# A change to a kernel

A Trainium2 kernel in Tile. Each change is traced through the code before it is run; then its result is given, and at the end why.

## The inputs

From the reference program:

~~~python
kernel_name = 'mk_seq_postln_d1_jaxref_r8_c759ae'
_drawn_inputs = setup_inputs
def setup_inputs(seed: int=0):
    np.random.seed(seed)
    _w = jnp.asarray
    def _L0_attn_setup():
        import jax, jax.numpy as jnp
        import numpy as np
        D_MODEL = 128
        N_HEADS = 16
        WINDOW = 32
        SEQ = 512
        BATCH = 1
        NEG_INF = -1e+30
        key = jax.random.key(seed)
        ks = jax.random.split(key, 5)
        scale = 0.02
        inp = {'x': jax.random.normal(ks[0], (BATCH, SEQ, D_MODEL), jnp.float32)}
        for i, name in enumerate(['Wq', 'Wk', 'Wv', 'Wo']):
            inp[name] = jax.random.normal(ks[1 + i], (D_MODEL, D_MODEL), jnp.float32) * scale
        for name in ['bq', 'bk', 'bv', 'bo']:
            inp[name] = jnp.zeros((D_MODEL,), jnp.float32)
        return inp
    _L0_attn_in = _L0_attn_setup()
    def _L0_ffn_setup():
        import jax, jax.numpy as jnp
        import numpy as np
        B, S, D, E, F, TOP_K = (4, 256, 128, 8, 512, 2)
        key = jax.random.key(seed)
        k0, k1, k2, k3 = jax.random.split(key, 4)
        init = lambda k, shape, fan: (jax.random.normal(k, shape, jnp.float32) / np.sqrt(fan)).astype(jnp.float32)
        return {'x': jax.random.normal(k0, (B, S, D), jnp.float32), 'gate_w': init(k1, (D, E), D), 'w1': init(k2, (E, D, F), D), 'b1': jnp.zeros((E, F), jnp.float32), 'w2': init(k3, (E, F, D), F), 'b2': jnp.zeros((E, D), jnp.float32)}
    _L0_ffn_in = _L0_ffn_setup()
    _d = {'L0_attn_x': _L0_attn_in['x'], 'L0_attn_Wq': _L0_attn_in['Wq'], 'L0_attn_bq': _L0_attn_in['bq'], 'L0_attn_Wk': _L0_attn_in['Wk'], 'L0_attn_bk': _L0_attn_in['bk'], 'L0_attn_Wv': _L0_attn_in['Wv'], 'L0_attn_bv': _L0_attn_in['bv'], 'L0_attn_Wo': _L0_attn_in['Wo'], 'L0_attn_bo': _L0_attn_in['bo'], 'L0_ffn_gate_w': _L0_ffn_in['gate_w'], 'L0_ffn_w1': _L0_ffn_in['w1'], 'L0_ffn_b1': _L0_ffn_in['b1'], 'L0_ffn_w2': _L0_ffn_in['w2'], 'L0_ffn_b2': _L0_ffn_in['b2']}
    _x0 = _d['L0_attn_x']
    _d['L0_attn_x'] = jax.random.normal(jax.random.fold_in(jax.random.key(seed), 1), (32, 256, 128), dtype=_x0.dtype)
    del _x0
    return _d
def setup_inputs(seed=0):
    import zlib
    import numpy as np
    out = dict(_drawn_inputs(seed))
    spreads = {'L0_attn_bq': (0.0, 0.8),
     'L0_attn_bk': (0.0, 0.8),
     'L0_attn_bv': (0.0, 0.1),
     'L0_attn_bo': (0.0, 0.1),
     'L0_ffn_b1': (0.0, 0.1),
     'L0_ffn_b2': (0.0, 0.1)}
    factors = {'L0_attn_Wq': 7.801, 'L0_attn_Wk': 7.443}
    for name, (base, spread) in spreads.items():
        noise = np.random.default_rng([zlib.crc32(name.encode()), seed]).standard_normal(out[name].shape)
        drawn = base * np.exp(spread * noise) if base else spread * noise
        out[name] = jnp.asarray(drawn.astype(out[name].dtype))
    for name, factor in factors.items():
        out[name] = (out[name] * factor).astype(out[name].dtype)
    return out
~~~

## The kernel

This version passes the check below. Parts that the changes do not touch are left out, as marked.

~~~python
# ... lines 1 to 3 stand in the diff
import concourse.tile as tile
from concourse import mybir
from concourse.bass import ts
from concourse.masks import make_identity
from concourse._compat import with_exitstack
F32 = mybir.dt.float32
# ... lines 10 to 15 stand in the diff
AX = mybir.AxisListType
PSUM = bass.MemoryType.PSUM
P = 128
TB = 512
NT = TB // P
W = 32
NEG = -1.0e30
# ... lines 23 to 83 stand in the diff
    tc: tile.TileContext,
    x: bass.AP,
    Wq: bass.AP,
    bq: bass.AP,
    Wk: bass.AP,
    bk: bass.AP,
    Wv: bass.AP,
    bv: bass.AP,
    Wo: bass.AP,
    bo: bass.AP,
# ... lines 94 to 99 left out
):
    nc = tc.nc
    B, S, D = x.shape
    E, _, F = w1.shape
    H = 16
    HD = D // H
    HG = P // W
    NG = H // HG
    NB = S // W
    NBLK = B * S // TB
    FC = F // P
    DE = D + E
    WC = F + FC * D + FC + D
    SCALE = 1.0 / math.sqrt(HD)
    xf = x.rearrange("b s d -> (b s) d").rearrange("(n j p) d -> n p j d", j=NT, p=P)
    of = out.rearrange("b s d -> (b s) d").rearrange("(n j p) d -> n p j d", j=NT, p=P)
    const = ctx.enter_context(tc.tile_pool(name="const", bufs=1))
    io = ctx.enter_context(tc.tile_pool(name="io", bufs=3))
    p1 = ctx.enter_context(tc.tile_pool(name="p1", bufs=1))
    p2 = ctx.enter_context(tc.tile_pool(name="p2", bufs=2))
    p3 = ctx.enter_context(tc.tile_pool(name="p3", bufs=3))
    small = ctx.enter_context(tc.tile_pool(name="small", bufs=3))
    keep = ctx.enter_context(tc.tile_pool(name="keep", bufs=1))
    wpool = ctx.enter_context(tc.tile_pool(name="wpool", bufs=6))
    dram = ctx.enter_context(tc.tile_pool(name="dram", bufs=1, space=bass.MemoryType.DRAM))
# ... lines 125 to 128 left out
    segs = []
    for n in SEGMENTS:
        R = n * TB // P + 2
        nt = E * R + E
# ... lines 133 to 138 left out
    seg_of = [g for g in segs for _ in range(g["n"])]
    assert len(seg_of) == NBLK
    xt = {}
    def load_x(i):
        xt[i] = io.tile([P, NT, D], F32, tag="x", name=f"x_{i}")
        nc.sync.dma_start(xt[i], xf[i])
    load_x(0)
    NR = E * FC + 4
    rows = const.tile([NR, P], F32, name="rows")
    nc.scalar.dma_start(rows[0 : E * FC, :], b1.rearrange("e (c f) -> (e c) f", f=P))
    for n, src in enumerate((bq, bk, bv, bo)):
# ... lines 150 to 156 left out
    for t, src in ((wq_sb, Wq), (wk_sb, Wk), (wv_sb, Wv), (wog[:, 0:D], Wo), (gate_sb, gate_w)):
        nc.sync.dma_start(t, src)
    wcat = dram.tile([E, P, WC], F32, name="wcat")
# ... lines 160 to 179 left out
    qmask = const.tile([P, HG], F32, name="qmask")
# ... lines 181 to 191 left out
    bq_c, bk_c, bv_c, bo_c = (biases[:, E * FC + n : E * FC + n + 1] for n in range(4))
    bqm = const.tile([P, HG], F32, name="bqm")
# ... lines 194 to 278 left out
    for g in segs:
# ... lines 280 to 282 left out
        base = const.tile([P, E + 1], F32, name=f"base_{g['first']}")
# ... lines 284 to 286 left out
        done = const.tile([1, E + 1], F32, name=f"done_{g['first']}")
        nc.gpsimd.iota(done, pattern=[[g["R"] // 2, E + 1]], base=0, channel_multiplier=0,
                       allow_small_or_imprecise_dtypes=True)
        g["done"] = done
    bank = ps_y.tile([P, 2 * 2 * P], F32, name="bank")
    xT_bank = bank[:, 0 : 2 * P]
    y_bank = bank[:, 2 * P :].rearrange("p (n d) -> p n d", d=D)
    issued = {}
    def apart(engine, dma, others, reason):
        if issued.get(engine) in others:
            engine.nop()
        ins = issued[engine] = dma()
        for o in others:
            tc.declare_no_dep(ins.ins, o.ins, reason=reason)
        return ins
# ... lines 302 to 318 stand in the diff
        nc.tensor.matmul(t[:, 0, :], wq_sb, d["xT"], start=True, stop=True)
        nc.tensor.matmul(t[:, 1, :], wk_sb, d["xT"], start=True, stop=True)
        for j in range(NT):
            nc.tensor.matmul(
                t[:, 2 + j // 2, (j % 2) * DE : (j % 2 + 1) * DE], d["xT"][:, ts(j, P)], wvg,
# ... lines 324 to 346 stand in the diff
    def v_in(i, h):
        nc.sync.dma_start(
            v_bds[i % 2][h * W : (h + 1) * W, :, h * W : (h + 1) * W],
            st[i]["vd"][:, h * W : (h + 1) * W].rearrange("(n k) c -> k n c", k=W),
        )
    def x_bias(i):
        vx = st[i]["vx"]
        xb = p2.tile([P, NT, DE], F32, tag="xb", name=f"xb_{i}")
        nc.gpsimd.tensor_tensor(xb[:, :, 0:D], xt[i], bcast(brow[:, 0:D], 1, NT), ALU.add)
        nc.gpsimd.tensor_tensor(
            xb[:, :, D:DE], vx[:, :, D:DE], bcast(brow[:, D:DE], 1, NT), ALU.add
        )
        st[i]["xb"] = xb
    def scores(i, u):
# ... lines 361 to 368 left out
        for n in range(NB):
            t0 = u * S + n * W
            for g in range(NG):
                rows_g = slice(g * W, (g + 1) * W)
                if n == 0:
                    keys = bcast(d["kT"][rows_g, t0 : t0 + W], 1, 2)
                else:
                    keys = d["kT"][rows_g, t0 - W : t0 + W]
# ... lines 377 to 382 left out
    def greatest(i, u, half):
        d = st[i]
        d["mx", u, half] = small.tile([P, 2 * NB], F32, tag="mx", name=f"mx_{i}_{u}_{half}")
        src = d["s_ps", u][:, 2 * half : 2 * half + 2].rearrange("p g n k -> p (g n) k")
        nc.vector.tensor_reduce(d["mx", u, half], src, AX.X, ALU.max)
    def less_max(i, u, half):
        d = st[i]
        gs = slice(2 * half, 2 * half + 2)
        nc.vector.tensor_tensor(
            d["s", u][:, gs].rearrange("p g n k -> p (g n) k"),
            d["s_ps", u][:, gs].rearrange("p g n k -> p (g n) k"),
            bcast(d["mx", u, half], 2, 2 * W), ALU.subtract,
        )
    def exps(i, u, half):
        s = st[i]["s", u][:, 2 * half : 2 * half + 2].rearrange("p g n k -> p (g n k)")
        nc.scalar.activation(s, s, AF.Exp, scale=SCALE)
    def transposed(i, u, half):
        gs = slice(2 * half, 2 * half + 2)
        if half == 0:
            st[i]["pT", u] = p1.tile([P, NG, NB * 2 * W], F32, tag="pT", name=f"pT_{i}_{u}")
        nc.vector.transpose(
            st[i]["pT", u][:, gs].rearrange("p g k -> p (g k)"),
            st[i]["s", u][:, gs].rearrange("p g n k -> p (g n k)"),
        )
    def weighted(i, u):
        d = st[i]
        a = ps([P, 2, S], f"a_ps_{i}_{u}")
        pT = d["pT", u]
# ... lines 411 to 416 left out
                )
        for n in range(NB):
            v = v_bds[i % 2][:, u * NB + n, :].rearrange("p (c g) -> p g c", g=NG)
            for g in range(NG):
                cols = min(2 * W, S - n * W)
                nc.tensor.matmul(
                    a[g * W : (g + 1) * W, 0, n * W : n * W + cols], v[:, g],
                    pT[:, g, (2 * n + 1) * W : (2 * n + 1) * W + cols],
                    start=False, stop=(n == NB - 1), skip_group_check=True,
                )
# ... lines 427 to 433 stand in the diff
    def scaled(i, u):
        aT = p1.tile([P, S], F32, tag="aT", name=f"aT_{i}_{u}")
        nc.vector.tensor_tensor(aT, st[i]["a", u][:, 0, :], st[i]["r", u], ALU.mult)
        st[i]["aT", u] = aT
    def output(i, u):
        d = st[i]
        t = ps([P, 2, DE], f"o_ps_{i}_{u}")
        for j in range(2):
            nc.tensor.matmul(t[:, j, :], d["aT", u][:, ts(j, P)], wog, start=True, stop=True)
        d["o", u] = t
    def residual(i, u):
# ... lines 445 to 451 stand in the diff
        for j in range(n):
            nc.vector.bn_stats(bn[:, j, :], src[:, j, 0:D])
            nc.vector.bn_aggr(mv[:, j, :], bn[:, j, :])
        return mv
    def root(mv, n, name):
        rstd = small.tile([P, n], F32, tag="rstd", name=f"rstd_{name}")
        nc.gpsimd.tensor_scalar(rstd, mv[:, :, 1], EPS, None, ALU.add)
        nc.gpsimd.tensor_tensor(rstd, rstd, minus_half[:, 0:n], ALU.pow)
        return rstd
    def rooted(i, u):
        st[i]["rstd", u] = root(st[i]["mv", u], 2, f"a{i}_{u}")
    def normed(i, u):
        d = st[i]
        if u == 0:
            d["x1"] = keep.tile([P, NT, D], F32, name=f"x1_{i}")
            d["lg"] = small.tile([P, NT, E], F32, tag="lg", name=f"lg_{i}")
        js = slice(2 * u, 2 * u + 2)
        xr, mv, rstd = d["xr", u], d["mv", u], d["rstd", u]
# ... lines 470 to 480 stand in the diff
        d = st[i]
        full = [P, NT, E]
        lg = d["lg"]
        kk = tiny(i, [P, 2, NT, E], "kk")
        def first_of_greatest(vals, n):
            m = tiny(i, [P, NT], f"m{n}")
            nc.vector.tensor_reduce(m, vals, AX.X, ALU.max)
            k = kk[:, n - 1]
            nc.vector.tensor_tensor(k, vals, bcast(m, 2, E), ALU.is_equal)
# ... lines 490 to 502 left out
        d.update(kk=kk, mb=mb, gap=gap)
    def ranks(i):
        mb = st[i]["mb"]
        r_ps = ps([P, NT + 1, E], f"r_ps_{i}")
        nc.tensor.matmul(
            r_ps[:, 0:NT, :], cnt_w[:, 0, :], mb, start=True, stop=False, skip_group_check=True
        )
        for j in range(NT):
            nc.tensor.matmul(
                r_ps[:, j + 1 : NT + 1, :], cnt_w[:, 1, :], bcast(mb[:, j, :], 1, NT - j),
                start=False, stop=(j == NT - 1), skip_group_check=True,
            )
        st[i]["r_ps"] = r_ps
    def place(i):
# ... lines 517 to 525 left out
        rows = keep.tile([P, 2, NT], I32, name=f"rows_{i}")
# ... lines 527 to 529 left out
    def scatter(i, j, n):
        d, g = st[i], seg_of[i]
        ins = apart(
            nc.gpsimd,
            lambda: nc.gpsimd.indirect_dma_start(
                g["xs"], bass.IndirectOffsetOnAxis(ap=d["rows"][:, n, j : j + 1], axis=0),
                d["x1"][:, j, :], None,
            ),
            g["scatters"] + g["reads"], "rows of their own",
        )
        g["scatters"] = g["scatters"] + [ins]
        d["scattered"] = g["scatters"]
    def share(i):
# ... lines 543 to 552 stand in the diff
        d, g = st[i], seg_of[i]
        rows = P if last else 2 * P
        m = d["m"][last]
        row = [1, E + 1]
        q = tiny(i, row, "q")
        shift = (rows - 1) / (2 * rows)
        nc.vector.tensor_scalar(
            q, g["base"][0:1], 1.0 / rows, shift if last else -shift, ALU.mult, ALU.add
        )
# ... lines 562 to 565 left out
            nc.vector.scalar_tensor_tensor(a, g["done"], -2.0, q, ALU.mult, ALU.add)
        else:
            nc.vector.tensor_tensor(a, q, g["done"], ALU.subtract)
# ... lines 569 to 580 left out
        sel = tiny(i, [1, 2, RMAX], f"sel{int(last)}", I32)
# ... lines 582 to 590 left out
        if last:
            tail = tiny(i, [1, E], "tail", I32)
            nc.vector.tensor_copy(tail, g["base"][0:1, 0:E])
            for e in range(E):
                r = nc.values_load(
                    tail[0:1, e : e + 1], engines=[SP], min_val=0, max_val=(g["nt"] - 1) * P,
                    skip_runtime_bounds_check_because="counts of a segment's tokens bound it",
                )
                ins = apart(
                    nc.sync, lambda: nc.sync.dma_start(g["xs"][bass.ds(r, P), :], zero_t),
                    g["scatters"] + g["reads"], "rows after all tokens of the expert",
                )
                g["scatters"] = g["scatters"] + [ins]
            d["scattered"] = g["scatters"]
        else:
            dn = tiny(i, row, "dn")
            nc.vector.tensor_tensor(dn, a, c, ALU.subtract)
            nc.vector.tensor_scalar(dn, dn, float(m), 0.0, ALU.add, ALU.max)
            nc.vector.tensor_tensor(dn, dn, a, ALU.min)
# ... lines 610 to 651 stand in the diff
        for c in range(2):
            f = ts(2 * half + c, P)
            if p["k"] == 2:
                nc.tensor.matmul(h_ps[:, c, :], p["ws"][0][:, f], p["xT"], start=True, stop=True)
                continue
            for n in range(p["nt"]):
                nc.tensor.matmul(
                    h_ps[:, c, ts(n, P)], p["ws"][n][:, f], p["xT"][:, ts(n, P)],
                    start=True, stop=True,
                )
    def gelu(p, half):
        if half == 0:
            p["h"] = p2.tile([P, FC, 2 * P], F32, tag="h", name=f"h_{p['name']}")
        for c in range(2):
            b = F + FC * D + 2 * half + c
            if p["k"] == 2:
                parts = [(slice(0, 2 * P), p["ws"][0])]
            else:
                parts = [(slice(n * P, (n + 1) * P), p["ws"][n]) for n in range(p["nt"])]
            for cols, w in parts:
                nc.scalar.activation(
                    p["h"][:, 2 * half + c, cols], p["h_ps"][half][:, c, cols], AF.Gelu,
                    bias=w[:, b : b + 1],
                )
    def down(p):
        y_ps = y_bank
        for n in range(p["nt"]):
            for c in range(FC):
                nc.tensor.matmul(
                    y_ps[:, n, :], p["h"][:, c, ts(n, P)],
                    p["ws"][n][:, F + c * D : F + (c + 1) * D],
                    start=(c == 0), stop=(c == FC - 1),
                )
        p["y_ps"] = y_ps
# ... lines 686 to 698 left out
    def stored(p, n):
        g, k = seg_of[p["i"]], p["k"]
        dst = g["ys"].rearrange("(t k p) d -> t p k d", k=k, p=P)[bass.ds(p["ids"][n], 1)]
        ins = apart(
# ... lines 703 to 708 left out
        )
        g["writes"].append(ins)
    def gather(i, j, n):
        d, g = st[i], seg_of[i]
        if (j, n) == (0, 0):
            d["yg"] = p2.tile([P, NT, 2, D], F32, tag="yg", name=f"yg_{i}")
        ins = nc.gpsimd.indirect_dma_start(
            d["yg"][:, j, n, :].bitcast(I32), None, g["ys"],
            bass.IndirectOffsetOnAxis(ap=d["rows"][:, n, j : j + 1], axis=0),
# ... lines 718 to 772 stand in the diff
        n = i - g["first"] + 1
        m = certain(n) - certain(n - 1)
# ... lines 775 to 879 stand in the diff
    "L0_ffn_w2", "L0_ffn_b2",
]
def kernel(**inputs):
    import numpy as _np
    import concourse.bacc as _bacc
    import concourse.tile as _tile
    from concourse import mybir as _mybir
    from concourse.bass_utils import run_bass_kernel_spmd as _run
    nc = _bacc.Bacc("TRN2", target_bir_lowering=False, num_devices=1)
    arrays, args = {}, []
    for name in _INS:
# ... lines 891 to 893 left out
        args.append(nc.dram_tensor(f"in_{name}_dram", a.shape, dt, kind="ExternalInput").ap())
    shape = tuple(inputs["L0_attn_x"].shape)
    args.append(nc.dram_tensor("out_0_dram", shape, _mybir.dt.float32, kind="ExternalOutput").ap())
# ... lines 897 to 900 left out
~~~

## The check

Each version is built for the chip and then run in the instruction-level simulator with its race detector on. The run must end, and the outputs must be finite and agree with the reference within bounds. A version can fail by a data race, a semaphore race, a deadlock, NaN or inf, wrong values, a read of memory that it has not written, or a refusal by the build. The simulator fills memory that was never written with NaN and refuses most reads of bytes that still belong to an earlier tile. Tile gives a tile its slot at its first write; tiles of one tag take their slots in the order in which the code first writes them, while other ready work may be reordered; a deadlock over slots is found when the kernel is built. The race detector takes semaphore waits and drains, with what follows from them, as order. Queue order serves between TensorE's matmuls and transposes, except in the row-tile case below; on another engine it does not order a compute instruction's write after an earlier compute instruction's read, whatever the distance. It also counts as data races, when nothing orders them, two engines on one PSUM bank and 32-partition quadrant, reads included; two matmuls from different row tiles of one tiling mode into one bank and quadrant; and two Pool instructions in which different Q7 cores both read or both write the same 16 partitions, the cores being counted from each operand's start partition. A wait on an engine's compute instruction covers its earlier compute instructions. Most reads of SBUF or PSUM bytes last written under another tensor's name are refused, padding included.

## Change 1, to the kernel above

~~~diff
--- before.py
+++ after.py
@@ -1,3 +1,4 @@
+import heapq
 import math
 from contextlib import ExitStack
 import concourse.bass as bass
@@ -10,6 +11,10 @@
 BF16 = mybir.dt.bfloat16
 I32 = mybir.dt.int32
 SP = mybir.EngineType.SP
+PE = mybir.EngineType.PE
+ACT = mybir.EngineType.Activation
+DVE = mybir.EngineType.DVE
+POOL = mybir.EngineType.Pool
 AFTER = mybir.DependencyInfo(mybir.DependencyClass.Sync, mybir.DependencyReason.DATA)
 AF = mybir.ActivationFunctionType
 ALU = mybir.AluOpType
@@ -23,61 +28,86 @@
 EPS = 1e-5
 RMAX = 21
 SEGMENTS = (8, 5, 3)
-UNIT = 18.27
-WHEN = dict(
-    load_x=-73.35,
-    x_transposed=-24.07,
-    project=-8.8,
-    projected=-7.0,
-    v_out=-4.32,
-    v_in=9.25,
-    x_bias=7.59,
-    scores=-3.61,
-    greatest=(2.5, 2.58),
-    less_max=(3.7, 4.56),
-    exps=(5.77, 6.72),
-    transposed=(7.8, 11.23),
-)
-THEN = dict(
-    weighted=2.24,
-    inverse=4.49,
-    scaled=6.3,
-    output=7.0,
-    residual=8.59,
-    rooted=11.6,
-    normed=13.38,
-    choose=13.5,
-    ranks=13.85,
-    place=15.29,
-    share=15.33,
-)
-SELECT = (-0.75, 8.68)
-SCATTER = (3.79, -2.93, 3.57, 20.66, 24.44, 15.22, 18.18, 15.6)
-GATHER = (2.67, 6.1, 8.85, 3.96, 11.68, 14.76, 14.3, 14.31)
-SLOTS = (5.5, 9.5, 13.42)
-PAIR = dict(
-    fetch=-12.77,
-    rows_transposed=-0.96,
-    up=(0.0, 0.6),
-    gelu=(1.82, 3.71),
-    down=4.4,
-    finish=5.82,
-    stored=(8.2, 7.2),
-)
-READY = 6.0
-AFTER_END = 4.54
-COMBINE = dict(
-    weigh=3.64,
-    summed=3.87,
-    conclude=10.49,
-    put_out=11.38,
-)
+RMAX = 21
+UNIT = 17.0
+DUE = dict(pair=0.0, down=0.0, fetch=-5.0, gather=20.0, scatter=0.0, project=-8.0, final=20.0, select=0.0, choose=0.0, then=0.0)
+SWITCH = 2.0
+ROUND_DUE = 36.0
 ROUND = 1.5 * 2.0**23
 def bcast(ap, axis, n):
     ap = ap.unsqueeze(axis)
     shape = list(ap.shape)
     shape[axis] = n
     return ap.to_broadcast(shape)
+class Plan:
+    LATENCY = {PE: 0.3, ACT: 0.15, DVE: 0.06, POOL: 0.15, SP: 0.05}
+    def __init__(self, **units):
+        self.free = dict(units)
+        self.stages, self.by_key = [], {}
+    def add(self, key, costs, run, needs=(), due=0.0, takes=(), gives=(), table=None, wait=0.0):
+        g = dict(
+            key=key, costs=costs, run=run, needs=list(needs), due=due, takes=takes, gives=gives,
+            table=table, wait=wait, n=len(self.stages), then=[],
+        )
+        self.stages.append(g)
+        self.by_key[key] = g
+    def order(self):
+        for g in self.stages:
+            g["missing"] = len(g["needs"])
+            for k in g["needs"]:
+                self.by_key[k]["then"].append(g)
+        engines = {e: None for g in self.stages for e in g["costs"]}
+        idle, ready = dict.fromkeys(engines, True), {e: [] for e in engines}
+        coming, out, table, count = [], [], None, 0
+        def later(t, what, x):
+            nonlocal count
+            count += 1
+            heapq.heappush(coming, (t, count, what, x))
+        for g in self.stages:
+            if not g["needs"]:
+                later(0.0, "ready", g)
+        while coming:
+            now = coming[0][0]
+            while coming and coming[0][0] <= now:
+                _, _, what, x = heapq.heappop(coming)
+                if what == "idle":
+                    idle[x] = True
+                elif what == "ready":
+                    for e in x["costs"]:
+                        ready[e].append(x)
+                else:
+                    for b in x["gives"]:
+                        self.free[b] += 1
+                    for g in x["then"]:
+                        g["missing"] -= 1
+                        if not g["missing"]:
+                            later(now, "ready", g)
+            for e in engines:
+                if not idle[e]:
+                    continue
+                best = None
+                for g in ready[e]:
+                    if all(self.free[b] >= g["takes"].count(b) for b in g["takes"]):
+                        at = g["due"] + SWITCH * (e is ACT and g["table"] not in (None, table))
+                        if best is None or (at, g["n"]) < best[0]:
+                            best = (at, g["n"]), g
+                if best is None:
+                    continue
+                g = best[1]
+                for o in g["costs"]:
+                    ready[o].remove(g)
+                for b in g["takes"]:
+                    self.free[b] -= 1
+                cost = g["costs"][e]
+                if e is ACT and g["table"] not in (None, table):
+                    cost, table = cost + 1.28, g["table"]
+                out.append((now, g, e))
+                idle[e] = False
+                later(now + cost, "idle", e)
+                later(now + cost + self.LATENCY[e] + g["wait"], "end", g)
+        stuck = {g["key"]: g["takes"] for r in ready.values() for g in r}
+        assert len(out) == len(self.stages), (stuck, self.free)
+        return out
 @with_exitstack
 def attention_moe_kernel(
     ctx: ExitStack,
@@ -302,17 +332,17 @@
     def after(ins, others, reason):
         for o in others:
             tc.add_manual_dep(ins.ins, o.ins.name, AFTER, reason=reason)
-    events = []
-    def at(t, f, *args):
-        events.append((t, len(events), f, args))
+    def copy(engine, out, in_):
+        nc.scalar.copy(out, in_) if engine is ACT else nc.vector.tensor_copy(out, in_)
     st = [dict() for _ in range(NBLK)]
     def x_transposed(i):
         t = ps([P, TB], f"x_ps_{i}")
         for j in range(NT):
             nc.tensor.transpose(t[:, ts(j, P)], xt[i][:, j, :], idn)
-        xT = p1.tile([P, TB], F32, tag="xT", name=f"xT_{i}")
-        nc.scalar.copy(xT, t)
-        st[i]["xT"] = xT
+        st[i]["x_ps"] = t
+    def x_copied(i, engine):
+        st[i]["xT"] = p1.tile([P, TB], F32, tag="xT", name=f"xT_{i}")
+        copy(engine, st[i]["xT"], st[i]["x_ps"])
     def project(i):
         d = st[i]
         t = ps_s.tile([P, NG, TB], F32, tag="s", name=f"qkv_ps_{i}")
@@ -324,23 +354,30 @@
                 start=True, stop=True,
             )
         d["qkv"] = t
-    def projected(i):
-        d = st[i]
-        t = d["qkv"]
-        q_bd = p1.tile([P, TB // W, HG, W], F32, tag="q_bd", name=f"q_bd_{i}")
-        for h in range(HG):
-            nc.scalar.activation(
-                q_bd[:, :, h, :], t[:, 0, :].rearrange("p (n q) -> p n q", q=W), AF.Identity,
-                bias=bqm[:, h : h + 1], scale=qmask[:, h : h + 1],
-            )
-        kT = p1.tile([P, TB], F32, tag="kT", name=f"kT_{i}")
-        nc.vector.tensor_scalar(kT, t[:, 1, :], bk_c, None, ALU.add)
-        vx = p1.tile([P, NT, DE], F32, tag="vx", name=f"vx_{i}")
-        nc.scalar.copy(
-            vx.rearrange("p (a b) c -> p a b c", b=2),
-            t[:, 2:4, 0 : 2 * DE].rearrange("p a (b c) -> p a b c", c=DE),
-        )
-        d.update(q_bd=q_bd, kT=kT, vx=vx)
+    def q_spread(i, h, engine):
+        d = st[i]
+        if "q_bd" not in d:
+            d["q_bd"] = p1.tile([P, TB // W, HG, W], F32, tag="q_bd", name=f"q_bd_{i}")
+        out = d["q_bd"][:, :, h, :]
+        in_ = d["qkv"][:, 0, :].rearrange("p (n q) -> p n q", q=W)
+        bias, scale = bqm[:, h : h + 1], qmask[:, h : h + 1]
+        if engine is ACT:
+            nc.scalar.activation(out, in_, AF.Identity, bias=bias, scale=scale)
+        else:
+            nc.vector.tensor_scalar(out, in_, scale, bias, ALU.mult, ALU.add)
+    def k_biased(i, engine):
+        kT = st[i]["kT"] = p1.tile([P, TB], F32, tag="kT", name=f"kT_{i}")
+        in_ = st[i]["qkv"][:, 1, :]
+        if engine is ACT:
+            nc.scalar.activation(kT, in_, AF.Identity, bias=bk_c)
+        else:
+            nc.vector.tensor_scalar(kT, in_, bk_c, None, ALU.add)
+    def v_copied(i, engine):
+        vx = st[i]["vx"] = p1.tile([P, NT, DE], F32, tag="vx", name=f"vx_{i}")
+        copy(
+            engine, vx.rearrange("p (a b) c -> p a b c", b=2),
+            st[i]["qkv"][:, 2:4, 0 : 2 * DE].rearrange("p a (b c) -> p a b c", c=DE),
+        )
     def v_out(i):
         vd = st[i]["vd"] = dram.tile([TB, D], F32, name=f"vd_{i}")
         nc.sync.dma_start(vd.rearrange("(j p) c -> p j c", p=P), st[i]["vx"][:, :, 0:D])
@@ -427,7 +464,6 @@
         d["a", u] = a
     def inverse(i, u):
         r = p2.tile([P, S], F32, tag="r", name=f"r_{i}_{u}")
-        nc.scalar.preload_act_table_set("natural_log_exp_and_others")
         nc.scalar.activation(r, st[i]["a", u][:, 1, :], AF.Ln)
         nc.scalar.activation(r, r, AF.Exp, scale=-1.0)
         st[i]["r", u] = r
@@ -445,7 +481,9 @@
         d = st[i]
         xr = p2.tile([P, 2, DE], F32, tag="xr", name=f"xr_{i}_{u}")
         nc.vector.tensor_tensor(xr, d["o", u], d["xb"][:, 2 * u : 2 * u + 2], ALU.add)
-        d["xr", u], d["mv", u] = xr, moments(xr, 2, f"a{i}_{u}")
+        d["xr", u] = xr
+    def measured(i, u):
+        st[i]["mv", u] = moments(st[i]["xr", u], 2, f"a{i}_{u}")
     def moments(src, n, name):
         bn = small.tile([P, n, 6], F32, tag="bn", name=f"bn_{name}")
         mv = small.tile([P, n, 2], F32, tag="mv", name=f"mv_{name}")
@@ -470,11 +508,20 @@
         nmr = small.tile([P, 2], F32, tag="nmr", name=f"nmr_{i}_{u}")
         nc.vector.scalar_tensor_tensor(nmr, mv[:, :, 0], -1.0, rstd, ALU.mult, ALU.mult)
         nc.vector.tensor_tensor(d["lg"][:, js, :], xr[:, :, D:DE], bcast(rstd, 2, E), ALU.mult)
+        d["nmr", u] = nmr
+    def applied(i, u, engine):
+        d = st[i]
+        xr, mv, rstd, nmr = (d[k, u] for k in ("xr", "mv", "rstd", "nmr"))
         for j in range(2):
-            nc.scalar.activation(
-                d["x1"][:, 2 * u + j, :], xr[:, j, 0:D], AF.Identity,
-                bias=nmr[:, j : j + 1], scale=rstd[:, j : j + 1],
-            )
+            out, in_ = d["x1"][:, 2 * u + j, :], xr[:, j, 0:D]
+            if engine is ACT:
+                nc.scalar.activation(
+                    out, in_, AF.Identity, bias=nmr[:, j : j + 1], scale=rstd[:, j : j + 1]
+                )
+            else:
+                nc.vector.tensor_scalar(
+                    out, in_, mv[:, j, 0:1], rstd[:, j : j + 1], ALU.subtract, ALU.mult
+                )
     def tiny(i, shape, tag, dtype=F32):
         return small.tile(shape, dtype, tag=tag, name=f"{tag}_{i}")
     def choose(i):
@@ -543,10 +590,13 @@
         d = st[i]
         th = tiny(i, [P, NT], "th")
         nc.scalar.activation(th, d["gap"], AF.Tanh, scale=0.5)
+        d["th"] = th
+    def shared(i):
+        th = st[i]["th"]
         c = keep.tile([P, NT, 2], F32, name=f"c_{i}")
         nc.vector.tensor_scalar(c[:, :, 0], th, 0.5, 0.5, ALU.mult, ALU.add)
         nc.vector.tensor_scalar(c[:, :, 1], th, -0.5, 0.5, ALU.mult, ALU.add)
-        d["c"] = c
+        st[i]["c"] = c
     def certain(n):
         return max(0, (n * 2 * TB - E * (2 * P - 1) + 2 * P - 1) // (2 * P))
     def select(i, last):
@@ -610,42 +660,41 @@
             nd = const.tile(row, F32, name=f"done_{i}_next")
             nc.vector.tensor_tensor(nd, dn, g["done"], ALU.add)
             g["done"] = nd
-    def fetch(p):
+    def fetch(p, n):
         i, g, sel = p["i"], seg_of[p["i"]], st[p["i"]]["sel"][p["k"] == 1]
-        d = st[i]
-        p["ws"], p["ids"] = [], []
-        xg = p3.tile([P, 2, D], F32, tag="xg", name=f"xg_{p['name']}")
-        p["xg"] = xg
-        k = p["k"]
-        for n, r in enumerate(p["rs"]):
-            e = nc.values_load(
-                sel[0:1, 0, r : r + 1], engines=[SP], min_val=0, max_val=E - 1,
-                skip_runtime_bounds_check_because="at most seven comparisons are summed",
-            )
-            w = wpool.tile([P, WC], F32, tag="w", name=f"w_{p['name']}_{n}")
-            nc.sync.dma_start(w, wcat[bass.ds(e, 1)].rearrange("o p f -> (o p) f"))
-            p["ws"] += [w] * k
-            t = nc.values_load(
-                sel[0:1, 1, r : r + 1], engines=[SP], min_val=0, max_val=g["nt"] // k - 1,
-                skip_runtime_bounds_check_because="counts of a segment's tokens bound it",
-            )
-            p["ids"].append(t)
-            src = g["xs"].rearrange("(t k p) d -> t p k d", k=k, p=P)[bass.ds(t, 1)]
-            ins = apart(
-                nc.sync,
-                lambda: nc.sync.dma_start(
-                    xg[:, n * k : (n + 1) * k, :], src.rearrange("o p k d -> (o p) k d")
-                ),
-                [o for o in g["scatters"] if o not in d["scattered"]], "later tokens",
-            )
-            after(ins, d["scattered"], "rows of the tile")
-            g["reads"].append(ins)
+        r, k = p["rs"][n], p["k"]
+        if n == 0:
+            p["xg"] = p3.tile([P, 2, D], F32, tag="xg", name=f"xg_{p['name']}")
+        e = nc.values_load(
+            sel[0:1, 0, r : r + 1], engines=[SP], min_val=0, max_val=E - 1,
+            skip_runtime_bounds_check_because="at most seven comparisons are summed",
+        )
+        w = wpool.tile([P, WC], F32, tag="w", name=f"w_{p['name']}_{n}")
+        nc.sync.dma_start(w, wcat[bass.ds(e, 1)].rearrange("o p f -> (o p) f"))
+        p["ws"] += [w] * k
+        t = nc.values_load(
+            sel[0:1, 1, r : r + 1], engines=[SP], min_val=0, max_val=g["nt"] // k - 1,
+            skip_runtime_bounds_check_because="counts of a segment's tokens bound it",
+        )
+        p["ids"].append(t)
+        src = g["xs"].rearrange("(t k p) d -> t p k d", k=k, p=P)[bass.ds(t, 1)]
+        known = st[i]["scattered"]
+        ins = apart(
+            nc.sync,
+            lambda: nc.sync.dma_start(
+                p["xg"][:, n * k : (n + 1) * k, :], src.rearrange("o p k d -> (o p) k d")
+            ),
+            [o for o in g["scatters"] if o not in known], "later tokens",
+        )
+        after(ins, known, "rows of the tile")
+        g["reads"].append(ins)
     def rows_transposed(p):
         t = xT_bank
         for n in range(p["nt"]):
             nc.tensor.transpose(t[:, ts(n, P)], p["xg"][:, n, :], idn)
+    def rows_copied(p, engine):
         p["xT"] = p3.tile([P, 2 * P], F32, tag="xTm", name=f"xTm_{p['name']}")
-        nc.scalar.copy(p["xT"][:, 0 : p["nt"] * P], t[:, 0 : p["nt"] * P])
+        copy(engine, p["xT"][:, 0 : p["nt"] * P], xT_bank[:, 0 : p["nt"] * P])
     def up(p, half):
         h_ps = ps_h.tile([P, 2, 2 * P], F32, tag="h", name=f"h_ps_{p['name']}_{half}")
         p["h_ps"][half] = h_ps
@@ -718,55 +767,123 @@
         )
         issued[nc.gpsimd] = ins
         after(ins, g["writes"], "rows of all tiles")
-    def weigh(i):
+    def weigh(i, engine):
         d = st[i]
         flat = d["yg"].rearrange("p j n d -> p (j n) d")
-        nc.gpsimd.tensor_tensor(
-            flat, flat, bcast(d["c"].rearrange("p j n -> p (j n)"), 2, D), ALU.mult
-        )
-    def summed(i):
-        d = st[i]
-        acc = p2.tile([P, NT, D], F32, tag="acc", name=f"acc_{i}")
-        nc.vector.tensor_tensor(acc, d["yg"][:, :, 0, :], d["yg"][:, :, 1, :], ALU.add)
-        nc.vector.tensor_tensor(acc, acc, d["x1"], ALU.add)
-        d["acc"], d["mvf"] = acc, moments(acc, NT, f"f{i}")
-    def conclude(i):
-        d = st[i]
-        acc, mv = d["acc"], d["mvf"]
-        rstd = root(mv, NT, f"f{i}")
-        o = io.tile([P, NT, D], F32, tag="o", name=f"o_{i}", bufs=2)
-        for j in range(NT):
-            nc.gpsimd.tensor_scalar(
-                o[:, j, :], acc[:, j, :], mv[:, j, 0:1], rstd[:, j : j + 1],
-                ALU.subtract, ALU.mult,
+        eng = nc.gpsimd if engine is POOL else nc.vector
+        eng.tensor_tensor(flat, flat, bcast(d["c"].rearrange("p j n -> p (j n)"), 2, D), ALU.mult)
+    def summed(i, engine):
+        d = st[i]
+        acc = d["acc"] = p2.tile([P, NT, D], F32, tag="acc", name=f"acc_{i}")
+        eng = nc.gpsimd if engine is POOL else nc.vector
+        eng.tensor_tensor(acc, d["yg"][:, :, 0, :], d["yg"][:, :, 1, :], ALU.add)
+    def last_moments(i):
+        d = st[i]
+        nc.vector.tensor_tensor(d["acc"], d["acc"], d["x1"], ALU.add)
+        d["mvf"] = moments(d["acc"], NT, f"f{i}")
+    def last_root(i):
+        st[i]["rstdf"] = root(st[i]["mvf"], NT, f"f{i}")
+    def last_bias(i):
+        d = st[i]
+        nmr = d["nmrf"] = small.tile([P, NT], F32, tag="nmrf", name=f"nmrf_{i}")
+        nc.vector.scalar_tensor_tensor(
+            nmr, d["mvf"][:, :, 0], -1.0, d["rstdf"], ALU.mult, ALU.mult
+        )
+    def conclude(i, j, engine):
+        d = st[i]
+        if "out" not in d:
+            d["out"] = io.tile([P, NT, D], F32, tag="o", name=f"o_{i}", bufs=2)
+        out, in_ = d["out"][:, j, :], d["acc"][:, j, :]
+        scale = d["rstdf"][:, j : j + 1]
+        if engine is ACT:
+            nc.scalar.activation(
+                out, in_, AF.Identity, bias=d["nmrf"][:, j : j + 1], scale=scale
             )
-        d["out"] = o
+        else:
+            eng = nc.gpsimd if engine is POOL else nc.vector
+            eng.tensor_scalar(out, in_, d["mvf"][:, j, 0:1], scale, ALU.subtract, ALU.mult)
     def put_out(i):
         nc.sync.dma_start(of[i], st[i]["out"])
+    plan = Plan(
+        s=1, m=1, h=2, xT_bank=1, y_bank=1,
+        x=3, xT=1, q_bd=1, kT=1, vx=1, v_bd=2, xb=2, sc=1, pT=1, r=2, aT=1, xr=2,
+        w=6, xg=3, xTm=3, hs=2, y=2, yg=2, acc=2, o=2,
+    )
+    add = plan.add
     for i in range(NBLK):
-        t0 = 2 * UNIT * i
+        t = 2 * UNIT * i
+        g = seg_of[i]
         if i:
-            at(t0 + WHEN["load_x"], load_x, i)
-        for f in (x_transposed, project, projected, v_out, x_bias):
-            at(t0 + WHEN[f.__name__], f, i)
+            add(("load_x", i), {SP: 0.39}, lambda i=i: load_x(i), due=t - 60, takes=("x",), wait=2.5)
+        tp = t + DUE["project"]
+        add(("x_transposed", i), {PE: 0.66}, lambda i=i: x_transposed(i),
+            [("load_x", i)] if i else [], tp, ("m",))
+        add(("x_copied", i), {ACT: 0.6, DVE: 0.7}, lambda e, i=i: x_copied(i, e),
+            [("x_transposed", i)], tp, ("xT",), ("m",))
+        add(("project", i), {PE: 2.65}, lambda i=i: project(i), [("x_copied", i)], tp, ("s",), ("xT",))
+        parts = [("q", i, h) for h in range(HG)]
         for h in range(HG):
-            at(t0 + WHEN["v_in"] + 0.3 * h, v_in, i, h)
+            add(("q", i, h), {ACT: 0.77, DVE: 0.77}, lambda e, i=i, h=h: q_spread(i, h, e),
+                [("project", i)], tp, ("q_bd",) if h == 0 else (), ())
+        for h in range(1, HG):
+            plan.by_key["q", i, h]["needs"].append(("q", i, 0))
+        add(("k", i), {DVE: 0.75, ACT: 0.65}, lambda e, i=i: k_biased(i, e),
+            [("project", i)], tp, ("kT",))
+        add(("v", i), {ACT: 0.61, DVE: 0.75}, lambda e, i=i: v_copied(i, e),
+            [("project", i)], tp, ("vx",))
+        parts += [("k", i), ("v", i)]
+        add(("spread", i), {SP: 0.0}, None, parts, tp, (), ("s",))
+        add(("v_out", i), {SP: 0.38}, lambda i=i: v_out(i), [("v", i)], tp, wait=2.2)
+        for h in range(HG):
+            add(("v_in", i, h), {SP: 0.48}, lambda i=i, h=h: v_in(i, h), [("v_out", i)], tp,
+                ("v_bd",) if h == 0 else (), wait=2.2)
+            if h:
+                plan.by_key["v_in", i, h]["needs"].append(("v_in", i, 0))
+        add(("x_bias", i), {POOL: 1.5}, lambda i=i: x_bias(i), [("v", i)], tp + 4, ("xb",), ("vx", "x"))
+        plan.by_key["x_bias", i]["needs"].append(("v_out", i))
         for u in range(2):
-            t = t0 + UNIT * u
-            at(t, scores, i, u)
+            ts_ = t + UNIT * u
+            k = (i, u)
+            add(("scores", *k), {PE: 2.35}, lambda k=k: scores(*k), [("spread", i)], ts_, ("s",),
+                ("q_bd", "kT") if u else ())
             for half in range(2):
-                for f in (greatest, less_max, exps, transposed):
-                    at(t + WHEN[f.__name__][half], f, i, u, half)
-            t += UNIT
-            for f in (weighted, inverse, scaled, output, residual, rooted, normed):
-                at(t + THEN[f.__name__], f, i, u)
-        for f in (choose, ranks, place, share):
-            at(t + THEN[f.__name__], f, i)
-        t += UNIT
-        for last in (False, True):
-            at(t + SELECT[last], select, i, last)
-        for n, s in enumerate(SCATTER):
-            at(t + s, scatter, i, n // 2, n % 2)
+                kh = (i, u, half)
+                add(("greatest", *kh), {DVE: 1.23}, lambda kh=kh: greatest(*kh), [("scores", *k)], ts_)
+                add(("less_max", *kh), {DVE: 1.23}, lambda kh=kh: less_max(*kh),
+                    [("greatest", *kh)] + [("less_max", i, u, 0)] * half, ts_,
+                    () if half else ("sc",), ("s",) if half else ())
+                add(("exps", *kh), {ACT: 1.04}, lambda kh=kh: exps(*kh), [("less_max", *kh)], ts_,
+                    table="exp")
+                add(("transposed", *kh), {DVE: 1.23}, lambda kh=kh: transposed(*kh),
+                    [("exps", *kh)] + [("transposed", i, u, 0)] * half, ts_,
+                    () if half else ("pT",), ("sc",) if half else ())
+            tw = ts_ + DUE["then"]
+            add(("weighted", *k), {PE: 2.2}, lambda k=k: weighted(*k),
+                [("transposed", *k, 1)] + [("v_in", i, h) for h in range(HG)], tw, ("m",),
+                ("pT", "v_bd") if u else ("pT",))
+            add(("inverse", *k), {ACT: 0.8}, lambda k=k: inverse(*k), [("weighted", *k)], tw, ("r",),
+                table="exp")
+            add(("scaled", *k), {DVE: 0.42}, lambda k=k: scaled(*k), [("inverse", *k)], tw, ("aT",),
+                ("m", "r"))
+            add(("output", *k), {PE: 0.47}, lambda k=k: output(*k), [("scaled", *k)], tw, ("m",), ("aT",))
+            add(("residual", *k), {DVE: 0.41}, lambda k=k: residual(*k),
+                [("output", *k), ("x_bias", i)], tw, ("xr",), ("m", "xb") if u else ("m",))
+            add(("measured", *k), {DVE: 0.92}, lambda k=k: measured(*k), [("residual", *k)], tw)
+            add(("rooted", *k), {POOL: 0.96}, lambda k=k: rooted(*k), [("measured", *k)], tw)
+            add(("normed", *k), {DVE: 0.34}, lambda k=k: normed(*k), [("rooted", *k)], tw)
+            add(("applied", *k), {ACT: 0.6, DVE: 0.7}, lambda e, k=k: applied(*k, e),
+                [("normed", *k)], tw, (), ("xr",))
+        td = tw + DUE["choose"]
+        add(("choose", i), {DVE: 2.3}, lambda i=i: choose(i), [("normed", i, 0), ("normed", i, 1)], td)
+        add(("ranks", i), {PE: 0.2}, lambda i=i: ranks(i), [("choose", i)], td, ("m",))
+        add(("place", i), {DVE: 1.0}, lambda i=i: place(i),
+            [("ranks", i)] + [("place", i - 1)] * (i > 0), td, (), ("m",))
+        add(("share", i), {ACT: 0.2}, lambda i=i: share(i), [("choose", i)], td + 10, table="gelu")
+        add(("shared", i), {DVE: 0.32}, lambda i=i: shared(i), [("share", i)], td + 10)
+        for j in range(NT):
+            for n in range(2):
+                add(("scatter", i, j, n), {POOL: 1.26}, lambda i=i, j=j, n=n: scatter(i, j, n),
+                    [("place", i), ("applied", i, j // 2)], td + DUE["scatter"], wait=1.8)
     pairs = []
     for i in range(NBLK):
         g = seg_of[i]
@@ -775,105 +892,95 @@
         rest = 2 * TB // P * n + E - 1 - 2 * certain(n) if n == g["n"] else 0
         assert max(m, rest) <= RMAX
         st[i].update(m={False: m, True: rest}, sel={})
+        t = 2 * UNIT * i + ROUND_DUE
+        last = [("place", i)]
+        for end, count in ((False, m), (True, rest)):
+            if count:
+                add(("select", i, end), {DVE: 2.6 if end else 2.1},
+                    lambda i=i, end=end: select(i, end), last, t + DUE["select"])
+                last = [("select", i, end)]
+        if last[0][0] == "select" and i + 1 < NBLK:
+            plan.by_key["place", i + 1]["needs"].append(last[0])
         rounds = [([r], 2) for r in range(m)]
         rounds += [(list(range(r, min(r + 2, rest))), 1) for r in range(0, rest, 2)]
-        for rs, k in rounds:
-            pairs.append(dict(
-                i=i, rs=rs, k=k, nt=len(rs) * k, name=f"{i}_{k}_{rs[0]}", h_ps={},
-                ready=UNIT * (2 * i + 4) + READY,
-            ))
-    events = [e for e in events if not (e[2] is select and st[e[3][0]]["m"][e[3][1]] == 0)]
-    slots = [UNIT * n + s for n in range(2 * NBLK + 2) for s in SLOTS]
-    slots += [slots[-1] + AFTER_END * (n + 1) for n in range(len(pairs))]
+        for n, (rs, k) in enumerate(rounds):
+            p = dict(i=i, rs=rs, k=k, nt=len(rs) * k, name=f"{i}_{k}_{rs[0]}", h_ps={}, ws=[], ids=[])
+            p["due"] = t + n * 2 * UNIT / max(5, len(rounds)) if i + 1 < NBLK else t + n * 4
+            pairs.append(p)
+    before = None
     for p in pairs:
-        while slots[0] < p["ready"]:
-            slots.pop(0)
-        t = p["t"] = slots.pop(0)
-        known = UNIT * (2 * p["i"] + 3) + max(SCATTER + SELECT) + 0.1
-        at(max(t + PAIR["fetch"], known), fetch, p)
-        at(t + PAIR["rows_transposed"], rows_transposed, p)
+        i, k, nt, name = p["i"], p["k"], p["nt"], p["name"]
+        due = p["due"] + DUE["pair"]
+        prev = lambda what: [(what, before["name"])] if before else []
+        scattered = [
+            ("scatter", b, j, n) for b in range(seg_of[i]["first"], i + 1)
+            for j in range(NT) for n in range(2)
+        ]
+        full = nt / 2
+        fetched = []
+        for n in range(len(p["rs"])):
+            first = [("fetch", before["name"], len(before["rs"]) - 1)] if before and n == 0 else fetched[-1:]
+            add(("fetch", name, n), {SP: 1.35}, lambda p=p, n=n: fetch(p, n),
+                [("select", i, k == 1)] + scattered + first, due + DUE["fetch"],
+                ("w", "xg") if n == 0 else ("w",), wait=3.5)
+            fetched.append(("fetch", name, n))
+        add(("rows_transposed", name), {PE: 0.33 * full}, lambda p=p: rows_transposed(p),
+            fetched + prev("rows_transposed"), due, ("xT_bank",), ("xg",))
+        add(("rows_copied", name), {ACT: 0.37, DVE: 0.42}, lambda e, p=p: rows_copied(p, e),
+            [("rows_transposed", name)], due, ("xTm",), ("xT_bank",))
         for half in range(2):
-            at(t + PAIR["up"][half], up, p, half)
-            at(t + PAIR["gelu"][half], gelu, p, half)
-        at(t + PAIR["down"], down, p)
-        at(t + PAIR["finish"], finish_pair, p)
+            last = [("up", name, 0)] if half else [(("up", before["name"], 1))] if before else []
+            add(("up", name, half), {PE: 0.9 * full}, lambda p=p, half=half: up(p, half),
+                [("rows_copied", name)] + last, due, ("h",), ("xTm",) if half else ())
+            add(("gelu", name, half), {ACT: 0.95 if k == 2 else 1.45 * full},
+                lambda p=p, half=half: gelu(p, half),
+                [("up", name, half)] + [("gelu", name, 0)] * half, due,
+                () if half else ("hs",), ("h",), table="gelu")
+        dd = due + DUE["down"]
+        add(("down", name), {PE: 1.8 * full}, lambda p=p: down(p),
+            [("gelu", name, 0), ("gelu", name, 1)] + prev("down"), dd, ("y_bank",), ("hs",))
+        add(("finish", name), {DVE: 0.42 if k == 2 else 0.57 * full}, lambda p=p: finish_pair(p),
+            [("down", name)], dd, ("y",), ("y_bank",) + ("w",) * len(p["rs"]))
         for n in range(len(p["rs"])):
-            at(t + PAIR["stored"][n], stored, p, n)
-    t_last = 0
-    for g in segs:
-        end = max(p["t"] for p in pairs if seg_of[p["i"]] is g) + PAIR["stored"][1] + 3
-        t = max(end, t_last)
-        for i in range(g["first"], g["first"] + g["n"]):
-            if t < UNIT * (2 * NBLK + 2):
-                u = math.ceil(t / UNIT)
-                u += u % 2
-                times = [UNIT * u + s for s in GATHER]
-            else:
-                times = [t + 1.3 * n for n in range(2 * NT)]
-            for n, s in enumerate(times):
-                at(s, gather, i, n // 2, n % 2)
-            for f in (weigh, summed, conclude, put_out):
-                at(times[-1] + COMBINE[f.__name__], f, i)
-            t = times[-1] + 1.0
-        t_last = t
-    needs = {
-        project: [x_transposed], projected: [project], v_out: [projected], x_bias: [projected],
-        scores: [projected], greatest: [scores], less_max: [greatest], exps: [less_max],
-        transposed: [exps], inverse: [weighted], scaled: [inverse], output: [scaled],
-        residual: [output, x_bias], rooted: [residual], normed: [rooted], ranks: [choose],
-        place: [ranks], share: [choose],
-    }
-    done = set()
-    def all_done(f, *keys):
-        for key in keys:
-            assert (f, *key) in done, (f.__name__, key)
-    halves = [(u, half) for u in range(2) for half in range(2)]
+            add(("stored", name, n), {SP: 0.36}, lambda p=p, n=n: stored(p, n),
+                [("finish", name)], dd, (), ("y",) if n + 1 == len(p["rs"]) else (), wait=2.2)
+            if n:
+                plan.by_key["stored", name, n]["needs"].append(("stored", name, n - 1))
+        before = p
+    for i in range(NBLK):
+        g = seg_of[i]
+        wrote = [
+            ("stored", p["name"], n) for p in pairs if seg_of[p["i"]] is g for n in range(len(p["rs"]))
+        ]
+        t = 2 * UNIT * (g["first"] + g["n"] + i - g["first"]) + DUE["gather"]
+        for n in range(2 * NT):
+            add(("gather", i, n), {POOL: 1.26}, lambda i=i, n=n: gather(i, n // 2, n % 2),
+                wrote + [("gather", i, 0)] * (n > 0) + [("gather", i - 1, 7)] * (i > 0 and n == 0),
+                t, ("yg",) if n == 0 else (), wait=1.8)
+        tf = t + DUE["final"]
+        add(("weigh", i), {POOL: 1.9, DVE: 1.25}, lambda e, i=i: weigh(i, e),
+            [("gather", i, n) for n in range(2 * NT)] + [("shared", i)], tf)
+        add(("summed", i), {POOL: 1.27, DVE: 0.68}, lambda e, i=i: summed(i, e), [("weigh", i)], tf,
+            ("acc",), ("yg",))
+        add(("last_moments", i), {DVE: 2.5}, lambda i=i: last_moments(i), [("summed", i)], tf)
+        add(("last_root", i), {POOL: 1.31}, lambda i=i: last_root(i), [("last_moments", i)], tf)
+        add(("last_bias", i), {DVE: 0.16}, lambda i=i: last_bias(i), [("last_root", i)], tf)
+        for j in range(NT):
+            add(("conclude", i, j), {ACT: 0.3, DVE: 0.34, POOL: 0.79},
+                lambda e, i=i, j=j: conclude(i, j, e),
+                [("last_bias", i)] + [("conclude", i, 0)] * (j > 0), tf,
+                ("o",) if j == 0 else (), ())
+        add(("put_out", i), {SP: 0.39}, lambda i=i: put_out(i), [("conclude", i, j) for j in range(NT)],
+            tf, (), ("o", "acc"), wait=2.2)
+    table = None
     with tc.manual_schedule():
-        for _, _, f, args in sorted(events, key=lambda e: e[:2]):
-            a = args if isinstance(args[0], int) else (args[0]["name"], *args[1:])
-            for g in needs.get(f, ()):
-                all_done(g, a[: 1 if g in (x_transposed, project, projected, x_bias) else 2])                     if g not in (greatest, less_max, exps) else all_done(g, a)
-            i = a[0]
-            if f is weighted:
-                all_done(transposed, (*a, 0), (*a, 1))
-                all_done(v_in, *((i, h) for h in range(HG)))
-            elif f is v_in:
-                all_done(v_out, (i,))
-                if i >= 2:
-                    all_done(weighted, (i - 2, 1))
-            elif f is choose:
-                all_done(normed, (i, 0), (i, 1))
-            elif f is select:
-                all_done(place, (i,))
-                assert (place, i + 1) not in done
-                if a[1] and st[i]["m"][False]:
-                    all_done(select, (i, False))
-            elif f is scatter:
-                all_done(place, (i,))
-            elif f is fetch:
-                p = args[0]
-                all_done(select, (p["i"], p["k"] == 1))
-                for b in range(seg_of[p["i"]]["first"], p["i"] + 1):
-                    all_done(scatter, *((b, j, n) for j in range(NT) for n in range(2)))
-            elif f is gather:
-                for p in pairs:
-                    if seg_of[p["i"]] is seg_of[i]:
-                        all_done(stored, *((p["name"], n) for n in range(len(p["rs"]))))
-            elif f is weigh:
-                all_done(gather, *((i, j, n) for j in range(NT) for n in range(2)))
-                all_done(share, (i,))
-            elif f is summed:
-                all_done(weigh, (i,))
-            elif f is conclude:
-                all_done(summed, (i,))
-            elif f is down:
-                all_done(gelu, (i, 0), (i, 1))
-            elif f is finish_pair:
-                all_done(down, (i,))
-            elif f is gelu:
-                all_done(up, a)
-            f(*args)
-            done.add((f, *a))
+        for _, g, engine in plan.order():
+            if engine is ACT and g["table"] not in (None, table):
+                table = g["table"]
+                if table == "exp":
+                    nc.scalar.preload_act_table_set("natural_log_exp_and_others")
+            if g["run"]:
+                g["run"](engine) if len(g["costs"]) > 1 else g["run"]()
 _INS = [
     "L0_attn_x", "L0_attn_Wq", "L0_attn_bq", "L0_attn_Wk", "L0_attn_bk", "L0_attn_Wv",
     "L0_attn_bv", "L0_attn_Wo", "L0_attn_bo", "L0_ffn_gate_w", "L0_ffn_w1", "L0_ffn_b1",
~~~

### Trace

**Step 1. The diff, in order.**
1. `heapq`, four engine names, and the `Plan` list scheduler. `RMAX` is repeated with the same value.
2. `x_transposed` is split from `x_copied`, and `projected` into `q_spread`, `k_biased`, `v_copied` (tags xT, q_bd, kT, vx; PSUM tag s).
3. `inverse` loses its table preload, which moves to the emission loop. `residual` and `normed` are split into `measured` and `applied`; `share` into `share` and `shared`.
4. `fetch` handles one n at a time. `rows_copied` is split off. The final stages are split.
5. The fixed-time events become `plan.add` calls with resource counts. The order comes from `plan.order()`, emitted under `tc.manual_schedule()`.

**Step 2. Arithmetic of the split stages.**
Is `q_spread` the same on DVE? ACT gives scale*in+bias with qmask and bqm. DVE gives in*scale, then +bias, with [P,1] operands. These are equal.
`applied` on DVE gives (x-mean)*rstd; ACT uses nmr = -mean*rstd. These are equal.
`conclude` uses `nmrf`, which `last_bias` writes before any conclude. GpSimd operands in `weigh`, `summed` and `conclude` are SBUF tiles, never PSUM. This closes.

**Step 3. Keys and needs.**
`plan.by_key["place", i + 1]` exists, since the first loop over i adds every place. `("fetch", before["name"], len(before["rs"]) - 1)` exists once `before` is set. `p["ws"]` and `p["ids"]` start as empty lists and the fetches are chained, so n=0 comes first. No missing name appears.

**Step 4. Do the counts in `Plan` match the pools?**
The plan has `x=3`, and `io` has `bufs=3`. `load_x` takes x; `x_bias` gives `("vx", "x")`. But the stage is added only under `if i:`. Block 0's tile is written by the printed line `load_x(0)`, outside the plan. So x_0 holds a slot that the count does not show, and `x_bias(0)` gives back a unit never taken. The plan permits four x tiles alive in three slots.

**Step 5. Is the extra tile really emitted early?**
At time 0 the SP candidates are `load_x` 1 to 15, which have no needs. Their due times are -26, 8, 42 and so on, but due only ranks: an idle engine takes any ready stage whose units are free.
SP emits load_x(1) at 0, load_x(2) at 0.39 and load_x(3) at 0.78, when x reaches 0.
x_bias(0) comes far later: x_transposed ends near 0.96, the copy near 1.7, project near 4.66, v near 6.2, v_out near 8.85, then x_bias from 8.85 to about 10.5.
So the write of x_3 stands before the last read of x_0, and x_3 must have x_0's slot.
The old schedule put load_x(3) at 36.27 and x_bias(0) at 7.59.

**Step 6. Does that first overrun alone close a cycle?**
x_bias(0) runs on Pool and needs x_0, `brow` and vx. vx comes from project(0) through ACT or DVE. None of these needs an SP instruction after load_x(3). If each engine only keeps its own order, this one resolves. If the build allocates strictly in emitted order, it already stops here. The printed lines do not show which.

**Step 7. The next trips.**
The surplus persists. At about 10.5 the unit from x_bias(0) lets SP emit load_x(4). v_in(0,1) to v_in(0,3) need v_in(0,0), which ends near 11.6, so they stand behind load_x(4).
Its slot is x_1's, released by x_bias(1), so SP stops until project(1) is done.
Is project(1) behind weighted(0,0), which needs v_in(0,h)? x_transposed(2) takes the only m near 6.2 and returns it only after x_copied(2), which needs xT from project(1). So project(1) is emitted first, near 24, and weighted(0,0) near 29. No cycle yet. load_x(5) at about 33 comes before v_in(1,1) at about 34; by the same m holding, project(2) again precedes weighted(1,0). Still open, but not closed.

**Step 8. A middle trip, with expert tiles.**
`certain`: n=1 gives 0, n=2 gives 263//256=1, n=3 gives 1287//256=5, n=4 gives 2311//256=9. So blocks 2 and 3 bring four pairs each.
In steady state load_x(k) is emitted as soon as x_bias(k-4) ends, since SP is often idle. It needs x_{k-3}'s slot, hence x_bias(k-3), hence project(k-3) on PE, a whole block period later.
In that period the plan, which thinks load_x costs 0.39, emits fetches on SP behind it, and then `rows_transposed` and `up` on PE, which read `p["xg"]` and the fetched weights.
Pair due times spread across the period, so some rows_transposed stands before project(k-3).
The Trainium skill (DMA page) says semaphore waits of a DMA happen on the issuing sequencer before dispatch, so a held load holds the later SP DMAs.
The cycle: load_x(k) waits for x_bias(k-3); that waits for project(k-3); PE reaches it only after rows_transposed of a pair; that waits for its fetch; the fetch is behind load_x(k) on SP.
`stored` is also on SP, so y slots close the same loop.

**Step 9. Remaining places, briefly.**
The units for w, xg, xTm, h, hs, y, yg, acc and o match the pools seen and are returned after the last reader. The small tags mv and rstd (bufs=3) are not counted, though two attention halves and two final blocks could be alive at once: a second, weaker slot risk.
Within the plan, x_transposed(i+3) could take m just before weighted(i,1) is ready and stall the plan. For i=0, weighted(0,1) is ready near 34.1 and m is freed near 34.5, so it closes there by a narrow margin.
Data order between engines is left to Tile's dependencies; all scatters up to block i are needs of each fetch, and `after(ins, known, ...)` still covers it if the earlier blocks' scatters are emitted before block i's last.

**Step 10. Forecast.**
The foremost fault is the uncounted x_0: `x=3` against `load_x(0)` outside the plan. It makes SP wait for a slot whose release is emitted later, and SP carries fetches and v_in that PE needs first. A slot deadlock, found at the build, is expected. A pass would need Tile to move later SP work ahead of the held load.

Verdict before the run: it deadlocks (chance of passing: 14 in 100).

### Result

The version was refused by the build.

~~~text
AssertionError: ({('x_transposed', 12): ('m',), ('project', 10): ('s',), ('x_transposed', 13): ('m',), ('weighted', 8, 1): ('m',), ('x_copied', 11): ('xT',), ('transposed', 9, 0, 0): ('pT',), ('less_max', 9, 1, 0): ('sc',), ('load_x', 14): ('x',), ('load_x', 15): ('x',)}, {'s': 0, 'm': 0, 'h': 2, 'xT_bank': 1, 'y_bank': 1, 'x': 0, 'xT': 0, 'q_bd': 1, 'kT': 1, 'vx': 1, 'v_bd': 0, 'xb': 0, 'sc': 0, 'pT': 0, 'r': 2, 'aT': 1, 'xr': 2, 'w': 6, 'xg': 3, 'xTm': 3, 'hs': 2, 'y': 2, 'yg': 2, 'acc': 2, 'o': 2})
  line 1005, in kernel: attention_moe_kernel(tc, *args)
  line 977, in attention_moe_kernel: for _, g, engine in plan.order():
  line 109, in order: assert len(out) == len(self.stages), (stuck, self.free)
~~~

## Trying a fix

Step 9 named this stall: `x_transposed(11)` holds `m` for `weighted(8,1)`. `x_copied(11)` lacks `xT`; `project(10)`, `s`; `less_max(9,1,0)`, `sc`; `transposed(9,0,0)`, `pT`. The transpose must reserve `xT` too. Step 4's extra `x` and step 9's uncounted `mv` and `rstd` need mending.

~~~diff
--- before.py
+++ after.py
@@ -487,5 +487,5 @@
     def moments(src, n, name):
         bn = small.tile([P, n, 6], F32, tag="bn", name=f"bn_{name}")
-        mv = small.tile([P, n, 2], F32, tag="mv", name=f"mv_{name}")
+        mv = small.tile([P, n, 2], F32, tag=f"mv{n}", name=f"mv_{name}")
         for j in range(n):
             nc.vector.bn_stats(bn[:, j, :], src[:, j, 0:D])
@@ -493,5 +493,5 @@
         return mv
     def root(mv, n, name):
-        rstd = small.tile([P, n], F32, tag="rstd", name=f"rstd_{name}")
+        rstd = small.tile([P, n], F32, tag=f"rstd{n}", name=f"rstd_{name}")
         nc.gpsimd.tensor_scalar(rstd, mv[:, :, 1], EPS, None, ALU.add)
         nc.gpsimd.tensor_tensor(rstd, rstd, minus_half[:, 0:n], ALU.pow)
@@ -807,5 +807,5 @@
     plan = Plan(
         s=1, m=1, h=2, xT_bank=1, y_bank=1,
-        x=3, xT=1, q_bd=1, kT=1, vx=1, v_bd=2, xb=2, sc=1, pT=1, r=2, aT=1, xr=2,
+        x=2, xT=1, q_bd=1, kT=1, vx=1, v_bd=2, xb=2, sc=1, pT=1, r=2, aT=1, xr=2,
         w=6, xg=3, xTm=3, hs=2, y=2, yg=2, acc=2, o=2,
     )
@@ -818,7 +818,7 @@
         tp = t + DUE["project"]
         add(("x_transposed", i), {PE: 0.66}, lambda i=i: x_transposed(i),
-            [("load_x", i)] if i else [], tp, ("m",))
+            [("load_x", i)] if i else [], tp, ("m", "xT"))
         add(("x_copied", i), {ACT: 0.6, DVE: 0.7}, lambda e, i=i: x_copied(i, e),
-            [("x_transposed", i)], tp, ("xT",), ("m",))
+            [("x_transposed", i)], tp, (), ("m",))
         add(("project", i), {PE: 2.65}, lambda i=i: project(i), [("x_copied", i)], tp, ("s",), ("xT",))
         parts = [("q", i, h) for h in range(HG)]
~~~

A transpose now takes `m` only with `xT` free, so its copy always returns `m`; due order puts `output` before the next `weighted` and `scores` before the next `project`. With `x=2`, block 0's tile is counted. Separate `mv` and `rstd` tags hold at most two tiles each, bounded by `xr` and `acc`. The new order has never been built, so uncounted small tags, registers or a race in left-out lines may still show. Chance of passing: 54 in 100.

The patched version passed the check.

The pass confirms that, with all hunks applied, the plan runs to its end and the emitted order builds and checks clean; the patched version was not run on a chip. Taking `m` and `xT` together cures the stall. It gives up transposing a block while the previous `xT` is still held. No run tested `x=2` or the split `mv` and `rstd` tags alone, so neither is proven needed.

## Why change 1 failed

A stage takes its units when it starts, and a later stage returns them. `due` only ranks the stages that are ready, so an idle unit goes to a block far ahead whose copy cannot yet start. Before the change the transpose and its copy were one event, placed by the fixed times of `WHEN`, and no stage held a counted unit. The failure is the assert in `Plan.order()`, before any planned stage is emitted.

On a chip. The build refuses this version, so no program exists and nothing reaches a chip.

The trace in hindsight. Step 9 found the pattern that struck, and then failed to follow it. It closed the matter on i = 0 "by a narrow margin", as if one block settled sixteen. Following `takes` and `gives` from `m` through `xT`, `s`, `sc` and `pT` back to `m` shows the ring without any timing.

Steps 8 and 10 forecast a slot deadlock in Tile. `plan.order()` returns its list only after the assert, so no planned stage was emitted and that cycle was never tested.

The uncounted x_0 of steps 4 and 5 is real in the plan. Thirteen loads against ten returns leave `'x': 0`, with blocks 10 to 13 alive against `bufs=3`. It is no link of the ring in the message, and `x=2` alone would leave that ring possible. The patched version has `x=2`, so it lacks that surplus.

To carry over. In a change to a greedy list scheduler with counted units, follow every stage that holds one unit until a later stage gets another, and look for a ring over all blocks. A due value that only ranks ready stages breaks such a ring only where the stage that must go first is already ready whenever the unit comes free and has the earlier due. The patched plan still rests on this for `scores` before the next `project`, and for `output` before the next `weighted`. Timing the first block does not rule a ring out.
